# A change to a kernel

A Trainium2 kernel in raw Bass. Each change is traced through the code before it is run; then its result is given, and at the end why.

## The inputs

From the reference program:

~~~python
kernel_name = 'mk_xattn_ffn_d2_seqx_r8_d462a8'
~~~

The reference program's inputs, by name, type and shape:

~~~text
x: float32 [16, 128, 128]
ctx_1024: float32 [16, 128, 128]
L0_xattn_WQ: float32 [128, 128]
L0_xattn_WK: float32 [128, 128]
L0_xattn_WV: float32 [128, 128]
L0_xattn_WO: float32 [128, 128]
L0_xattn_bO: float32 [128]
L0_ffn_rw1: float32 [128, 128]
L0_ffn_rb1: float32 [128]
L0_ffn_rw2: float32 [128, 8]
L0_ffn_rb2: float32 [8]
L0_ffn_ew1: float32 [8, 128, 256]
L0_ffn_eb1: float32 [8, 256]
L0_ffn_ew2: float32 [8, 256, 128]
L0_ffn_eb2: float32 [8, 128]
L1_xattn_Wq: float32 [128, 128]
L1_xattn_bq: float32 [128]
L1_xattn_Wk: float32 [128, 128]
L1_xattn_bk: float32 [128]
L1_xattn_Wv: float32 [128, 128]
L1_xattn_bv: float32 [128]
L1_xattn_Wo: float32 [128, 128]
L1_xattn_bo: float32 [128]
L1_ffn_sim_matrix: float32 [128, 16]
L1_ffn_gates: float32 [16]
L1_ffn_q_proj: float32 [16, 128, 128]
L1_ffn_k_proj: float32 [16, 128, 128]
L1_ffn_v_proj: float32 [16, 128, 128]
L1_ffn_o_proj: float32 [16, 128, 128]
~~~

## The kernel

This version passes the check below. Parts that the changes do not touch are left out, as marked.

~~~python
import concourse.bass as bass
from concourse import mybir
from contextlib import ExitStack
import numpy as np
F32, F32R, BF16, U32 = mybir.dt.float32, mybir.dt.float32r, mybir.dt.bfloat16, mybir.dt.uint32
ALU = mybir.AluOpType
ACT = mybir.ActivationFunctionType
AX = mybir.AxisListType
B, S, D = 16, 128, 128
H, HD = 16, 8
KD = 4
QUADS, PER = 4, 4
SLOTS = 32
NEGMAX = 24
E0, H0 = 8, 256
HC = H0 // 128
E1 = 16
G, GT = 4, 4
GW = GT * S
EPS = 1e-5
TINY = 1e-24
SCALE = HD ** -0.5
SCALE1 = D ** -0.5
def r2(ap):
    return ap.bitcast(F32)
class Core:
    def __init__(self, nc, ctx):
        self.nc, self.ctx, self.phases = nc, ctx, 0
        self.bank = [ctx.enter_context(nc.psum_tensor(f"bank{i}", [128, 512], F32)) for i in range(8)]
        self.rooms, self.ew_place, self.proj_place = ExitStack(), ExitStack(), ExitStack()
        self.x = self.sb("x_res", [128, B, D])
    def sb(self, name, shape, dt=F32):
        return self.ctx.enter_context(self.nc.sbuf_tensor(name, shape, dt))
    def room(self):
        self.rooms.close()
        return lambda *what: self.at(self.rooms, *what)
    def at(self, stack, name, shape, dt=F32):
        return stack.enter_context(self.nc.sbuf_tensor(f"{name}_{self.phases}", shape, dt))
    def sem(self, name):
        one = self.nc.alloc_semaphore(name=name)
        self.sems.append(one)
        return one
    def phase(self, build, a):
        self.sems = []
        self.phases += 1
        PASSED.append(self.sem(f"passed{self.phases}"))
        build(self.nc, self, a)
        self.nc.clear_and_free_semaphores(self.sems)
        self.nc.all_engine_barrier()
def chain(eng, sem):
    count = [0]
    def link(ins):
        count[0] += 1
        ins.then_inc(sem, 1)
        eng.wait_ge(sem, count[0])
    return link
PASSED = []
def stand(eng, sem, value):
    eng.wait_ge(sem, value)
    eng.sem_inc(PASSED[-1], 1)
def setup(nc, k, a):
    sb, sem = k.sb, k.sem
    k.ident = sb("ident", [128, 128])
    k.identr = sb("identr", [128, 128], F32R)
    k.identb = sb("identb", [128, 128], BF16)
    k.mask1 = sb("mask1", [128, S])
    k.mask_qk = sb("mask_qk", [128, PER, S], BF16)
    k.ones = sb("ones", [128, 128])
    k.iota = sb("iota", [128, E1])
    k.sel0 = sb("sel0", [128, E0, 128], F32R)
    k.sel1 = sb("sel1", [128, E1, 128], F32R)
    k.mhalf = sb("mhalf", [128, B])
    k.rope = sb("rope", [128, 2, HD])
    k.wq, k.wkv, k.wo, k.bo = [], [], [], []
    everywhere = lambda name: a[name].partition_broadcast(128)
    loads = [(k.x[:], a["x"]), (k.ident[:], a["c_ident"]), (k.mask1[:], a["c_mask"]),
             (k.iota[:], a["c_iota"]), (k.rope[:], a["c_rope"])]
    for n in range(2):
        k.wq.append(sb(f"wq{n}", [128, 128]))
        k.wkv.append(sb(f"wkv{n}", [128, 256]))
        k.wo.append(sb(f"wo{n}", [128, 128]))
        k.bo.append(sb(f"bo{n}", [128, 128]))
    k.bq = sb("bq", [128, 128])
    k.bkv = sb("bkv", [128, 256])
    k.sim = sb("sim", [128, E1])
    k.gates = sb("gates", [128, E1])
    own = [[(k.wq[n][:], a[f"wqT{n}"]), (k.wkv[n][:, 0:128], a[f"wkT{n}"]), (k.wkv[n][:, 128:256], a[f"wvT{n}"]),
            (k.wo[n][:], a[f"woT{n}"]), (k.bo[n][:], everywhere(f"bo{n}"))] for n in range(2)]
    loads += own[0]
    k.rw1 = sb("rw1", [128, 128])
    k.rb1 = sb("rb1", [128, 1])
    k.rw2 = sb("rw2", [128, E0])
    k.rb2 = sb("rb2", [128, E0])
    k.eb1 = sb("eb1", [128, E0, HC])
    k.eb2 = sb("eb2", [128, D])
    k.sn = sb("sn", [128, E1])
    k.sig = sb("sig", [128, E1])
    k.sq, k.nrm = sb("sim_sq", [128, E1]), sb("sim_nrm", [128, 2, E1])
    k.xn = sb("xn", [128, 2, D])
    k.xnT = sb("xnT", [128, 2, S])
    k.stat = sb("stat", [128, 2, 6])
    k.mv = sb("mv", [128, 2, 2])
    k.rstd = sb("rstd", [128, 2, 1])
    k.on = sb("on", [128, 2, D])
    k.ot = sb("ot", [128, 2, S])
    proj_o = sb("proj_o", [128, E1, 128])
    k.p1 = [k.at(k.proj_place, f"proj{n}", [128, E1, 128]) for n in range(3)] + [proj_o]
    k.ew1 = k.at(k.ew_place, "ew1", [128, E0, H0])
    k.ew2 = k.at(k.ew_place, "ew2", [128, E0, HC, D])
    later = [[(k.rw1[:], a["rw1"]), (k.rb1[:], a["rb1"]), (k.rw2[:], a["rw2"]), (k.rb2[:], everywhere("rb2")),
              (k.ew1[:], a["ew1"]), (k.eb1[:], a["eb1"]), (k.ew2[:], a["ew2"]),
              (k.eb2[0:E0, :], a["eb2"]), (k.eb2[E0:2 * E0, :], a["eb2"]),
              (k.sim[:], a["sim"]), (k.gates[:], everywhere("gates")),
              (k.bq[:], everywhere("bq")), (k.bkv[:, 0:128], everywhere("bk")),
              (k.bkv[:, 128:256], everywhere("bv"))] + own[1],
             [(k.p1[n][:], a[f"proj{n}"]) for n in range(4)]]
    k.weights_in = [nc.alloc_semaphore(name=f"weights_in{n}") for n in range(2)]
    k.weight_loads = [len(group) for group in later]
    attention_room(k)
    s_load, s_pool, s_c, s_z = sem("setup_load"), sem("setup_pool"), sem("setup_dve"), sem("zeroed")
    with nc.Block() as block:
        @block.sync
        def _(sp):
            for dst, src in loads:
                sp.dma_start(dst, src).then_inc(s_load, 16)
            sp.wait_ge(s_load, 16 * len(loads))
            for group, done in zip(later, k.weights_in):
                for dst, src in group:
                    sp.dma_start(dst, src).then_inc(done, 16)
        @block.gpsimd
        def _(pool):
            zero_pads(pool, k, s_z)
            pool.memset(k.ones[:], 1.0).then_inc(s_pool, 1)
            pool.memset(k.mhalf[:], -0.5).then_inc(s_pool, 1)
            pool.wait_ge(s_pool, 2)
        @block.vector
        def _(dve):
            zero_apart(dve, k.kexp + k.q2exp)
            dve.wait_ge(s_load, 16 * len(loads))
            dve.tensor_copy(k.identr[:], k.ident[:]).then_inc(s_c, 1)
            dve.tensor_copy(k.identb[:], k.ident[:]).then_inc(s_c, 1)
            dve.tensor_copy(k.mask_qk[:], k.mask1[:].unsqueeze(1).broadcast_to([128, PER, S])).then_inc(s_c, 1)
            dve.wait_ge(s_c, 3)
def zero_pads(pool, k, done):
    for n in range(2):
        pool.memset(r2(k.kpad[n][:]), 0.0).then_inc(done, 1)
        pool.memset(r2(k.qpad[n][:]), 0.0).then_inc(done, 1)
        pool.memset(k.vaug[n][:], 0.0).then_inc(done, 1)
    pool.wait_ge(done, 6)
    for n in range(2):
        pool.memset(r2(k.kpad[n][:, :, NEGMAX:NEGMAX + 2]), 1.0).then_inc(done, 1)
        pool.memset(k.vaug[n][:, :, HD], 1.0).then_inc(done, 1)
    pool.wait_ge(done, 10)
def zero_apart(eng, which):
    for apart in which:
        eng.memset(r2(apart[:]), 0.0)
def attention_room(k):
    sb = k.room()
    k.kpad = [sb(f"kpad{n}", [128, H, SLOTS], F32R) for n in range(2)]
    k.qpad = [sb(f"qpad{n}", [128, H, SLOTS], F32R) for n in range(2)]
    k.kexp = [sb(f"kexp{n}", [128, QUADS, PER, S], F32R) for n in range(2)]
    k.q2exp = [sb(f"q2exp{n}", [128, QUADS, PER, S], F32R) for n in range(2)]
    k.vaug = [sb(f"vaug{n}", [128, H, SLOTS]) for n in range(2)]
    k.ctxc = sb("ctxc", [128, 2, S])
    k.qraw = sb("qraw", [128, 2, D])
    k.kvraw = sb("kvraw", [128, 2, 2 * D])
    k.pve = sb("pve", [128, 2, QUADS * S])
    k.rt = sb("rope_tmp", [128, 2, 2, D])
    k.kd = [sb(f"kd{n}", [128, QUADS, S], F32R) for n in range(KD)]
    k.q1 = [sb(f"q1{n}", [128, QUADS, S], F32R) for n in range(2)]
    k.q2 = [sb(f"q2{n}", [128, QUADS, S], F32R) for n in range(2)]
    k.pt = [sb(f"pt{n}", [128, PER, S]) for n in range(QUADS)]
    k.negm = sb("negm", [128, 2, H])
    k.rden = sb("rden", [128, 2, H])
def ffn_room(k, n):
    k.rooms.close()
    k.ew_place.close()
    if n:
        k.proj_place.close()
        k.p1l = [k.at(k.proj_place, f"proj_low{m}", [128, E1, 128], F32R) for m in range(3)]
    else:
        k.ew1l = k.at(k.ew_place, "ew1_low", [128, E0, H0], F32R)
        k.ew2l = k.at(k.ew_place, "ew2_low", [128, E0, HC, D], F32R)
    sb = k.room()
    k.tn, k.tT = sb("t", [128, B, D]), sb("tT", [128, B, S])
    k.stat16, k.mv16, k.rstd16 = sb("stat16", [128, B, 6]), sb("mv16", [128, B, 2]), sb("rstd16", [128, B])
    k.wT, k.wpad = sb("wT", [128, B * S], F32R), sb("wpad", [128, B, 128], F32R)
    k.lg, k.ex, k.sel, k.tmp, k.best = (sb(s, [128, B, E1]) for s in ("logits", "ex", "chosen", "tmp", "best"))
    k.top, k.rn = sb("top", [128, 3, B]), sb("rn", [128, 2, B])
    k.hs, k.hw = ([sb(f"{s}{m}", [128, GW]) for m in range(2)] for s in ("hs", "hw"))
    k.zh, k.zl = ([sb(f"{s}{m}", [128, GW], F32R) for m in range(4)] for s in ("z_high", "z_low"))
    k.yT = sb("yT", [128, GW])
    if n:
        k.p1h = [sb(f"proj_high{m}", [128, E1, 128], F32R) for m in range(3)]
        k.oT, k.pT, k.vt, k.probs = (sb(s, [128, GW]) for s in ("oT", "probsT", "v_rows", "probs"))
        k.qkv = [sb(f"qkv{m}", [128, GW]) for m in range(3)]
        k.nm4 = sb("nm4", [128, 3 * GT])
    else:
        k.ew1h, k.ew2h = sb("ew1_high", [128, E0, H0], F32R), sb("ew2_high", [128, E0, HC, D], F32R)
        k.th, k.tl = sb("tT_high", [128, B, S], F32R), sb("tT_low", [128, B, S], F32R)
        k.silu = sb("router_silu", [128, G, GW])
def attention(nc, k, a, n):
    rope = n == 1
    if n:
        attention_room(k)
        s_z = k.sem("zeroed_again")
        with nc.Block() as block:
            @block.gpsimd
            def _(pool):
                zero_pads(pool, k, s_z)
                zero_apart(pool, k.q2exp[1:])
            @block.vector
            def _(dve):
                zero_apart(dve, k.kexp + k.q2exp[:1])
                dve.wait_ge(k.weights_in[0], 16 * k.weight_loads[0])
    ctxT = a["ctxT"]
    IN, TK, TQ, SC, ST, PV = k.bank[0], k.bank[1], k.bank[2], k.bank[3:5], k.bank[5:7], k.bank[7]
    sem = lambda s: k.sem(f"L{n}_{s}")
    (xn_r, kv_r, kvc_r, xt_r, xtc_r, q_r, qc_r, kpad_r, ktr_r, kd_r, qpad_r, qtr_r, q1_r, vaug_r,
     s_r, max_r, slot_r, rez_r, q2tr_r, q2_r, st_r, exp_r, prob_r, pv_r, pvc_r, otr_r, on_r, ot_r, otc_r, op_r,
     res_r, var_r, rstd_r, kspin_r, khi_r, qspin_r, qhi_r, den_r, slot0_r, stat_r, bias_r, bo_r, qbias_r) = map(sem, (
        "xn", "kv", "kv_copied", "xT", "xT_copied", "q", "q_copied", "kpad", "k_turned", "kd",
        "qpad", "q_turned", "q1", "vaug", "scores", "max", "slots", "rezeroed", "q2_turned", "q2",
        "scoresT", "exp", "probs", "pv", "pv_copied", "pv_turned", "o", "oT", "oT_copied", "outproj",
        "residual", "var", "rstd", "k_spun", "k_high", "q_spun", "q_high", "den", "slot0", "stat", "k_bias", "x_bias", "q_bias"))
    kexp_r = [sem(f"kexp{m}") for m in range(2)]
    ctx_in = [sem(f"ctx_in{m}") for m in range(2)]
    q2exp_r = [sem(f"q2exp{m}") for m in range(2)]
    if n:
        prob_r = exp_r
    def early(b, by=2):
        return isinstance(b, int) and b < by
    def steps(eng, step):
        for b in range(-1, KD):
            step(b, b % KD)
        with eng.Fori(1, B // KD - 1) as i:
            for m in range(KD):
                step(i * KD + m, m)
        for b in range(B - KD, B + 2):
            step(b, b % KD)
    def isin(b):
        return not isinstance(b, int) or 0 <= b < B
    with nc.Block() as block:
        @block.sync
        def _(sp):
            def load_ctx(b, par):
                if not early(b):
                    stand(sp, kv_r, b - 1)
                sp.dma_start(k.ctxc[:, par, :], ctxT[:, bass.ds(b * S, S)]).then_inc(ctx_in[par], 16)
            def apart(dst, src, done):
                for j in range(PER):
                    rows = slice(SLOTS * j, SLOTS * (j + 1))
                    sp.dma_start(r2(dst[rows, :, j, :]), r2(src[rows, :, :])).then_inc(done, 16)
            def step(b, m):
                par, p, pp = m % 2, b + 1, 1 - m % 2
                if isin(b + 2):
                    load_ctx(b + 2, par)
                if isin(p):
                    stand(sp, kd_r, p + 1)
                    if not early(p):
                        sp.wait_ge(s_r, QUADS * (p - 1))
                    apart(k.kexp[pp], k.kd[(m + 1) % KD], kexp_r[pp])
                if isin(b):
                    stand(sp, q2_r, b + 1)
                    if not early(b):
                        sp.wait_ge(st_r, QUADS * (b - 1))
                    apart(k.q2exp[par], k.q2[par], q2exp_r[par])
            load_ctx(0, 0)
            steps(sp, step)
        @block.gpsimd
        def _(pool):
            def step(b, m):
                par, p, pp, s = m % 2, b + 1, 1 - m % 2, b - 1
                if isin(p + 1):
                    rstd(pool, k, p + 1, par, var_r, rstd_r)
                if isin(s):
                    stand(pool, q2tr_r, s + 1)
                    pool.memset(r2(k.qpad[pp][:, :, NEGMAX:NEGMAX + 2]), 0.0).then_inc(rez_r, 1)
                if isin(b):
                    if not early(b):
                        stand(pool, pv_r, QUADS * (b - 1))
                    heads = lambda t: t.rearrange("p (h d) -> p h d", d=HD)
                    v = heads(k.kvraw[:, par, D:2 * D])
                    if rope:
                        pool.tensor_tensor(k.vaug[par][:, :, 0:HD], v, heads(k.bkv[:, D:2 * D]), ALU.add).then_inc(vaug_r, 1)
                    else:
                        pool.tensor_copy(k.vaug[par][:, :, 0:HD], v).then_inc(vaug_r, 1)
                    pool.wait_ge(xn_r, b + 1)
                    pool.tensor_tensor(tile_of(k.x, b), tile_of(k.x, b), k.bo[n][:], ALU.add).then_inc(bo_r, 1)
                if isin(p):
                    stand(pool, qc_r, p + 1)
                    if isin(s):
                        stand(pool, rez_r, s + 1)
                    src = k.qraw[:, pp, :]
                    if rope:
                        pool.tensor_tensor(src, src, k.bq[:], ALU.add).then_inc(qbias_r, 1)
                        pool.wait_ge(qbias_r, p + 1)
                        src = spin(pool, k, src, 1, qspin_r, 4 * p)
                    split(pool, k.qpad[pp], src, (0, 1), 2, qhi_r, p, qpad_r)
                if isin(s) and n == 0:
                    for q in range(QUADS):
                        stand(pool, exp_r, QUADS * s + q + 1)
                        pool.affine_select(out=k.pt[q][:], in_=k.pt[q][:], compare_op=ALU.is_ge, fill=0.0, base=0,
                                           pattern=[[0, PER], [1, S]], channel_multiplier=-1).then_inc(prob_r, 1)
            rstd(pool, k, 0, 0, var_r, rstd_r)
            steps(pool, step)
        @block.scalar
        def _(act):
            def exps(s, quads):
                for q in quads:
                    act.wait_ge(st_r, QUADS * s + q + 1)
                    if not early(s, 1):
                        act.wait_ge(pv_r, QUADS * (s - 1) + q + 1)
                    act.activation(k.pt[q][:], ST[q % 2][:], ACT.Exp, scale=SCALE).then_inc(exp_r, 1)
            def step(b, m):
                par, p, pp, s, t = m % 2, b + 1, 1 - m % 2, b - 1, b - 2
                if isin(p):
                    act.wait_ge(kv_r, p + 1)
                    act.wait_ge(xt_r, p + 1)
                    if not early(p):
                        act.wait_ge(kpad_r, 2 * (p - 1))
                        act.wait_ge(vaug_r, p - 1)
                    act.activation(k.kvraw[:, pp, :], IN[:, 0:256], ACT.Copy).then_inc(kvc_r, 1)
                    if not early(p):
                        act.wait_ge(q_r, p - 1)
                    act.activation(k.xnT[:, pp, :], IN[:, 384:512], ACT.Copy).then_inc(xtc_r, 1)
                if isin(t):
                    act.wait_ge(pv_r, QUADS * (t + 1))
                    if not early(t):
                        act.wait_ge(otr_r, t - 1)
                    act.activation(k.pve[:, par, :], PV[:], ACT.Copy).then_inc(pvc_r, 1)
                if isin(p):
                    act.wait_ge(q_r, p + 1)
                    if not early(p):
                        act.wait_ge(qpad_r, 2 * (p - 1))
                    act.activation(k.qraw[:, pp, :], IN[:, 256:384], ACT.Copy).then_inc(qc_r, 1)
                    act.wait_ge(ktr_r, p + 1)
                    if not early(p, KD):
                        act.wait_ge(st_r, QUADS * (p - KD + 1))
                        act.wait_ge(kexp_r[pp], 32 * (p - pp))
                    act.activation(k.kd[(m + 1) % KD][:], TK[:], ACT.Copy).then_inc(kd_r, 1)
                if isin(s):
                    exps(s, (0, 1))
                if isin(t):
                    act.wait_ge(ot_r, t + 1)
                    if not early(t):
                        act.wait_ge(op_r, t - 1)
                    act.activation(k.ot[:, par, :], IN[:, 0:128], ACT.Copy).then_inc(otc_r, 1)
                if isin(s):
                    exps(s, (2, 3))
                if isin(b):
                    act.wait_ge(q2tr_r, b + 1)
                    if not early(b):
                        act.wait_ge(q2exp_r[par], 32 * (b - par))
                    act.activation(k.q2[par][:], TK[:], ACT.Copy).then_inc(q2_r, 1)
                if isin(p):
                    act.wait_ge(qtr_r, p + 1)
                    if not early(p):
                        act.wait_ge(s_r, QUADS * (p - 1))
                    act.activation(k.q1[pp][:], TQ[:], ACT.Copy).then_inc(q1_r, 1)
            steps(act, step)
        @block.vector
        def _(dve):
            def maxima(b, par, quads):
                for q in quads:
                    dve.wait_ge(s_r, QUADS * b + q + 1)
                    dve.tensor_reduce(k.negm[:, par, PER * q:PER * q + PER],
                                      SC[q % 2][:].rearrange("p (h s) -> p h s", s=S), AX.X, ALU.max,
                                      negate=True).then_inc(max_r, 1)
            def step(b, m):
                par, p, pp, t = m % 2, b + 1, 1 - m % 2, b - 2
                if isin(p + 1):
                    moments(dve, k, p + 1, par, stat_r, var_r)
                if isin(p):
                    if not early(p):
                        dve.wait_ge(ktr_r, p - 1)
                    dve.wait_ge(kvc_r, p + 1)
                    src = k.kvraw[:, pp, 0:D]
                    if rope:
                        dve.tensor_tensor(src, src, k.bkv[:, 0:D], ALU.add).then_inc(bias_r, 1)
                        dve.wait_ge(bias_r, p + 1)
                        src = spin(dve, k, src, 0, kspin_r, 4 * p)
                    split(dve, k.kpad[pp], src, (0, 2), 1, khi_r, p, kpad_r)
                if isin(b):
                    maxima(b, par, (0, 1))
                if isin(t):
                    dve.wait_ge(otr_r, t + 1)
                    pv = TQ[:].rearrange("p (h d) -> p h d", d=SLOTS)
                    dve.reciprocal(k.rden[:, par, :], pv[:, :, HD]).then_inc(den_r, 1)
                    dve.wait_ge(den_r, t + 1)
                    if not early(t):
                        dve.wait_ge(ot_r, t - 1)
                    dve.tensor_tensor(k.on[:, par, :].rearrange("p (h d) -> p h d", d=HD), pv[:, :, 0:HD],
                                      k.rden[:, par, :].unsqueeze(2).broadcast_to([128, H, HD]), ALU.mult).then_inc(on_r, 1)
                if isin(b):
                    maxima(b, par, (2, 3))
                    dve.wait_ge(max_r, QUADS * (b + 1))
                    dve.wait_ge(qtr_r, b + 1)
                    slot = k.qpad[par][:, :, NEGMAX:NEGMAX + 2]
                    dve.tensor_copy(slot[:, :, 0], k.negm[:, par, :]).then_inc(slot0_r, 1)
                    dve.wait_ge(slot0_r, b + 1)
                    dve.tensor_tensor(slot[:, :, 1], k.negm[:, par, :], r2(slot[:, :, 0]), ALU.subtract)\
                       .then_inc(slot_r, 1)
                if isin(p + 1):
                    normed(dve, k, p + 1, par, k.xn[:, par, :], rstd_r, xn_r, xt_r, b + 1)
                if isin(t):
                    dve.wait_ge(op_r, t + 1)
                    dve.wait_ge(bo_r, t + 1)
                    xt = tile_of(k.x, t)
                    dve.tensor_tensor(xt, IN[:, 128:256], xt, ALU.add).then_inc(res_r, 1)
            norm(dve, k, 0, 0, k.xn[:, 0, :], stat_r, var_r, rstd_r, xn_r, None, 0)
            steps(dve, step)
        @block.tensor
        def _(pe):
            def step(b, m):
                par, p, pp, s, t = m % 2, b + 1, 1 - m % 2, b - 1, b - 2
                def pass1(quads):
                    for q in quads:
                        if not early(QUADS * b + q):
                            pe.wait_ge(max_r, QUADS * b + q - 1)
                        if n == 0:
                            pe.matmul(SC[q % 2][:], k.identb[:], k.mask_qk[:], start=True, stop=False,
                                      skip_group_check=True)
                        pe.matmul(SC[q % 2][:], k.q1[par][:, q, :], k.kexp[par][:, q, :, :], start=n == 1,
                                  stop=True, skip_group_check=n == 0).then_inc(s_r, 1)
                def pass2(quads):
                    for q in quads:
                        if not early(QUADS * s + q):
                            pe.wait_ge(exp_r, QUADS * s + q - 1)
                        pe.matmul(ST[q % 2][:], k.kd[(m - 1) % KD][:, q, :], k.q2exp[pp][:, q, :, :], start=True,
                                  stop=True).then_inc(st_r, 1)
                if isin(p):
                    pe.wait_ge(ctx_in[pp], 8 * (p - pp) + 16)
                    if not early(p, 1):
                        pe.wait_ge(qc_r, p)
                    if not early(t, 1):
                        pe.wait_ge(res_r, t)
                    pe.matmul(IN[:, 0:256], k.ctxc[:, pp, :], k.wkv[n][:], start=True, stop=True).then_inc(kv_r, 1)
                    pe.wait_ge(xn_r, p + 1)
                    pe.transpose(IN[:, 384:512], k.xn[:, pp, :], k.ident[:]).then_inc(xt_r, 1)
                if isin(t):
                    pe.wait_ge(vaug_r, t + 1)
                    if not early(t, 1):
                        pe.wait_ge(pvc_r, t)
                    for q in range(QUADS):
                        pe.wait_ge(prob_r, QUADS * t + q + 1)
                        for j in range(PER):
                            mm = pe.matmul(PV[SLOTS * j:SLOTS * (j + 1), q * S:q * S + S],
                                           k.vaug[par][:, PER * q + j, :], k.pt[q][:, j, :], start=True, stop=True)
                        mm.then_inc(pv_r, 1)
                if isin(b):
                    pe.wait_ge(kexp_r[par], 32 * (b - par) + 64)
                    pe.wait_ge(q1_r, b + 1)
                    pass1((0, 1))
                if isin(p):
                    pe.wait_ge(kvc_r, p + 1)
# ... lines 457 to 499 left out
            steps(pe, step)
def turn(pe, bank, pad, identr, done):
    for q in range(QUADS):
        mm = pe.matmul(bank[:, q * S:q * S + S], pad[:, PER * q:PER * q + PER, :], identr[:], start=True, stop=True)
    mm.then_inc(done, 1)
def split(eng, pad, src, hi, lo, first, count, done):
    s3 = src.rearrange("p (h d) -> p h d", d=HD)
    at = lambda n: pad[:, :, n * HD:n * HD + HD]
    slots = pad[:].rearrange("p h (s d) -> p h s d", d=HD)[:, :, hi[0]:hi[1] + 1:hi[1] - hi[0], :]
    eng.tensor_copy(slots, s3.unsqueeze(2).broadcast_to([128, H, 2, HD])).then_inc(first, 1)
    stand(eng, first, count + 1)
    eng.tensor_tensor(at(lo), s3, r2(at(hi[0])), ALU.subtract).then_inc(done, 2)
def spin(eng, k, src, which, sem, count):
    t1, t2 = k.rt[:, which, 0, :], k.rt[:, which, 1, :]
    v = lambda x: x.rearrange("p (h d) -> p h d", d=HD)
    half = HD // 2
    cos = k.rope[:, 0:1, :].broadcast_to([128, H, HD])
    sin = k.rope[:, 1:2, :]
    eng.tensor_tensor(v(t1), v(src), cos, ALU.mult).then_inc(sem, 1)
    eng.tensor_tensor(v(t2)[:, :, 0:half], v(src)[:, :, half:HD], sin[:, :, 0:half].broadcast_to([128, H, half]),
                      ALU.mult).then_inc(sem, 1)
    eng.tensor_tensor(v(t2)[:, :, half:HD], v(src)[:, :, 0:half], sin[:, :, half:HD].broadcast_to([128, H, half]),
                      ALU.mult).then_inc(sem, 1)
    eng.wait_ge(sem, count + 3)
# ... lines 524 to 526 left out
def tile_of(t, b):
    return t[:, b, :] if isinstance(b, int) else t[:, bass.ds(b, 1), :].rearrange("p a d -> p (a d)")
def rstd(pool, k, b, par, var_r, rstd_r):
    stand(pool, var_r, b + 1)
    pool.tensor_scalar(k.rstd[:, par, :], k.mv[:, par, 1:2], EPS, None, ALU.add).then_inc(rstd_r, 1)
    pool.wait_ge(rstd_r, 2 * b + 1)
    pool.tensor_tensor(k.rstd[:, par, :], k.rstd[:, par, :], k.mhalf[:, 0:1], ALU.pow).then_inc(rstd_r, 1)
def moments(dve, k, b, par, stat_r, var_r):
    dve.bn_stats(k.stat[:, par, :], tile_of(k.x, b)).then_inc(stat_r, 1)
    stand(dve, stat_r, b + 1)
    dve.bn_aggr(k.mv[:, par, :], k.stat[:, par, :]).then_inc(var_r, 1)
def normed(dve, k, b, par, out, rstd_r, xn_r, used, used_at):
    dve.wait_ge(rstd_r, 2 * (b + 1))
    if used is not None and not (isinstance(b, int) and b < 2):
        dve.wait_ge(used, used_at)
    dve.tensor_scalar(out, tile_of(k.x, b), k.mv[:, par, 0:1], k.rstd[:, par, :],
                      ALU.subtract, ALU.mult).then_inc(xn_r, 1)
def norm(dve, k, b, par, out, stat_r, var_r, rstd_r, xn_r, used, used_at):
    moments(dve, k, b, par, stat_r, var_r)
    normed(dve, k, b, par, out, rstd_r, xn_r, used, used_at)
def after(eng, sem, value):
    if not (isinstance(value, int) and value <= 0):
        eng.wait_ge(sem, value)
def halves(k, n):
    return list(zip(k.p1[0:3], k.p1h, k.p1l)) if n else [(k.ew1, k.ew1h, k.ew1l), (k.ew2, k.ew2h, k.ew2l)]
def route(nc, k, n):
    ffn_room(k, n)
# ... lines 554 to 559 left out
    E = E1 if n else E0
    TR, HR, LG = k.bank[0:4], k.bank[4:6], k.bank[6]
    group = lambda t, g: t[:, g * GT:(g + 1) * GT, :]
    flat = lambda t: t.rearrange("p t s -> p (t s)")
    wide = lambda x: x.unsqueeze(2).broadcast_to([128, B, E])
# ... lines 565 to 567 left out
    with nc.Block() as block:
        @block.gpsimd
        def _(pool):
            link = chain(pool, pchain_r)
            pool.memset(r2(k.wpad[:]), 0.0).then_inc(pad_r, 1)
            rows = lambda first: k.ident[:, first:first + E].unsqueeze(2).broadcast_to([128, E, 128])
            pool.wait_ge(pad_r, 1)
            SEL = k.sel1 if n else k.sel0
            pool.tensor_tensor(SEL[:], rows(0), rows(E), ALU.add).then_inc(sel_r, 1)
            pool.wait_ge(sel_r, 1)
            pool.wait_ge(mv_r, B)
            var = k.mv16[:, :, 1]
            link(pool.tensor_scalar(k.rstd16[:], var, EPS, None, ALU.add))
            pool.tensor_tensor(k.rstd16[:], k.rstd16[:], k.mhalf[:], ALU.pow).then_inc(rstd_r, 1)
            pool.wait_ge(rstd_r, 1)
            if n:
                r = k.rn[:, 0, :]
                link(pool.tensor_tensor(r, k.rstd16[:], k.rstd16[:], ALU.mult))
                link(pool.tensor_tensor(r, r, var, ALU.mult))
                link(pool.tensor_scalar(r, r, float(D), TINY, ALU.mult, ALU.max))
                pool.tensor_tensor(r, r, k.mhalf[:], ALU.pow).then_inc(rn_r, 1)
                pool.wait_ge(n2c_r, 1)
                link(pool.tensor_tensor(k.nrm[:, 1, :], k.nrm[:, 0, :], k.mhalf[:, 0:E1], ALU.pow))
                pool.tensor_tensor(k.sn[:], k.sim[:], k.nrm[:, 1, :], ALU.mult).then_inc(sn_r, 1)
            for g in range(G):
                if n == 0:
                    pool.wait_ge(t_r, GT * (g + 1))
                    pool.tensor_tensor(group(k.x, g), group(k.x, g), group(k.tn, g), ALU.add).then_inc(kept_r, 1)
            for i, (whole, high, low) in enumerate(weights):
                pool.wait_ge(high_r, i + 1)
                pool.tensor_tensor(low[:], whole[:], r2(high[:]), ALU.subtract).then_inc(low_r, 1)
            if n == 0:
                for g in range(G):
                    pool.wait_ge(th_r, g + 1)
                    pool.tensor_tensor(group(k.tl, g), group(k.tT, g), r2(group(k.th, g)), ALU.subtract).then_inc(tl_r, 1)
        @block.vector
        def _(dve):
            if n:
                dve.wait_ge(k.weights_in[0], 16 * k.weight_loads[0])
                dve.tensor_tensor(k.sq[:], k.sim[:], k.sim[:], ALU.mult).then_inc(sq_r, 1)
            for b in range(B):
# ... lines 609 to 668 left out
        def _(act):
            act.wait_ge(k.weights_in[n], 16 * k.weight_loads[n])
            for whole, high, _ in weights:
                act.activation(high[:], whole[:], ACT.Copy).then_inc(high_r, 1)
            if n:
                act.wait_ge(sq_r, 1)
                act.activation(k.sig[:], k.gates[:], ACT.Exp, scale=-1.0).then_inc(gate_r, 1)
            for g in range(G):
                act.wait_ge(tt_r, GT * (g + 1))
                act.activation(flat(group(k.tT, g)), TR[g][:], ACT.Copy).then_inc(ttc_r, 1)
            if n == 0:
                for g in range(G):
                    act.wait_ge(hr_r, g + 1)
                    act.activation(k.silu[:, g, :], HR[g % 2][:], ACT.Silu, bias=k.rb1[:]).then_inc(hrc_r, 1)
                for g in range(G):
                    act.activation(flat(group(k.th, g)), TR[g][:], ACT.Copy).then_inc(th_r, 1)
            act.wait_ge(for_exp, 1)
            act.activation(ex, ex, ACT.Exp).then_inc(exped, 1)
            for g in range(0, G, 2):
                act.wait_ge(turned, g + 1)
                act.activation(k.wT[:, g * GW:(g + 1) * GW], TR[g][:], ACT.Copy).then_inc(out_r, 1)
        @block.tensor
        def _(pe):
            def logits(g):
                for t in range(GT):
                    b = g * GT + t
                    rows = k.silu[:, g, t * S:(t + 1) * S] if n == 0 else k.tT[:, b, :]
                    pe.wait_ge(hrc_r if n == 0 else ttc_r, g + 1)
                    if n:
                        pe.wait_ge(sn_r, 1)
                    pe.matmul(LG[:, b * E:(b + 1) * E], rows, k.sn[:] if n else k.rw2[:], start=True, stop=True)\
                      .then_inc(lg_r, 1)
            if n:
                pe.wait_ge(sq_r, 1)
                pe.matmul(LG[:, 0:E1], k.ones[:], k.sq[:], start=True, stop=True).then_inc(n2_r, 1)
            for g in range(G):
                for t in range(GT):
                    b = g * GT + t
                    pe.wait_ge(t_r, b + 1)
                    pe.transpose(TR[g][:, t * S:t * S + S], k.tn[:, b, :], k.ident[:]).then_inc(tt_r, 1)
            for g in range(G):
                if n == 0:
                    pe.wait_ge(ttc_r, g + 1)
                    after(pe, hrc_r, g - 1)
                    pe.matmul(HR[g % 2][:], k.rw1[:], flat(group(k.tT, g)), start=True, stop=True).then_inc(hr_r, 1)
                if g:
                    logits(g - 1)
            logits(G - 1)
            pe.wait_ge(wpad_r, 1)
            if n == 0:
                pe.wait_ge(th_r, G)
            for g in range(G):
                for t in range(GT):
                    mm = pe.matmul(TR[g][:, t * S:t * S + S], k.wpad[:, g * GT + t, :], k.identr[:],
                                   start=True, stop=True)
                mm.then_inc(turned, 1)
ATTEND_PE, ATTEND_DVE, ATTEND_ACT = (3, 9, 12), (6, 10, 14), (6, 8, 11)
OUT_PE, OUT_AT, ADD_AT = 1, 1, 2
def three(pe, out, w, x, first, last):
    (wh, wl), (xh, xl) = w, x
    pe.matmul(out, wh, xh, start=first, stop=False)
    pe.matmul(out, wl, xh, start=False, stop=False)
    return pe.matmul(out, wh, xl, start=False, stop=last)
def experts0(nc, k):
    sem = lambda s: k.sem(f"X0_{s}")
    WB, U, Y, T = k.bank[0:2], k.bank[2:4], k.bank[4], k.bank[5]
    wb_r, u_r, silu_r, hw_r, high_r, low_r, down_r, y_r, yc_r, yt_r, res_r = map(sem, (
        "wB", "up", "silu", "weighted", "high", "low", "down", "y", "y_copied", "yT", "residual"))
    N = E0 * HC
    LAG, Z = 4, 4
    def groups(eng, body):
        body(0)
        with eng.Fori(1, G) as g:
            body(g)
        body(G)
    with nc.Block() as block:
        def low(eng, v):
            eng.tensor_tensor(k.zl[v % Z][:], k.hw[v % 2][:], r2(k.zh[v % Z][:]), ALU.subtract).then_inc(low_r, 1)
        @block.gpsimd
        def _(pool):
            with pool.Fori(0, G) as g:
                for v in range(N):
                    u = g * N + v
                    pool.wait_ge(high_r, u + 1)
                    low(pool, v)
        @block.vector
        def _(dve):
            def body(g):
                for v in range(N):
                    u = g * N + v
                    if v == LAG + 4 and not (isinstance(g, int) and g == 0):
                        dve.wait_ge(yt_r, g)
                        xg = k.x[:, bass.ds((g - 1) * GT, GT), :]
                        dve.tensor_tensor(xg, T[:].rearrange("p (t d) -> p t d", d=D), xg, ALU.add).then_inc(res_r, 1)
                    if isinstance(g, int) and g == G:
                        continue
                    e, c = v // HC, v % HC
                    if c == 0:
                        after(dve, wb_r, g * E0 + e + 1)
                    after(dve, silu_r, u + 1)
                    after(dve, low_r, u - 1)
                    dve.tensor_tensor(k.hw[c][:], k.hs[c][:], WB[e % 2][:], ALU.mult).then_inc(hw_r, 1)
            groups(dve, body)
        @block.scalar
        def _(act):
            def body(g):
                def high(u, v):
                    if isinstance(g, int) and u < 0:
                        return
                    act.wait_ge(hw_r, u + 1)
                    after(act, down_r, u + 1 - Z)
                    act.activation(k.zh[v % Z][:], k.hw[v % 2][:], ACT.Copy).then_inc(high_r, 1)
                for v in range(N):
                    u = g * N + v
                    if v == LAG and not (isinstance(g, int) and g == 0):
                        act.wait_ge(y_r, g)
                        act.activation(k.yT[:], Y[:], ACT.Copy).then_inc(yc_r, 1)
                    if not (isinstance(g, int) and g == G):
                        e, c = v // HC, v % HC
                        after(act, u_r, u + 1)
                        after(act, hw_r, u - 1)
                        act.activation(k.hs[c][:], U[c][:], ACT.Silu, bias=k.eb1[:, e, c:c + 1]).then_inc(silu_r, 1)
                    if not (isinstance(g, int) and g == G and v):
                        high(u - 1, (v - 1) % N)
            groups(act, body)
        @block.tensor
        def _(pe):
            def body(g):
                first, end = isinstance(g, int) and g == 0, isinstance(g, int) and g == G
                def down(v, u):
                    e, c = v // HC, v % HC
                    if v == 0:
                        if not first:
                            stand(pe, yc_r, g)
                        pe.matmul(Y[:], k.eb2[0:2 * E0, :], r2(k.wT[0:2 * E0, bass.ds(g * GW, GW)]), start=True, stop=False)
                    pe.wait_ge(low_r, u + 1)
                    three(pe, Y[:], (k.ew2h[:, e, c, :], k.ew2l[:, e, c, :]), (k.zh[v % Z][:], k.zl[v % Z][:]),
                          False, v == N - 1).then_inc(down_r, 1)
                for v in range(N):
                    u = g * N + v
                    e, c = v // HC, v % HC
                    if not end:
                        if c == 0:
                            after(pe, hw_r, u - 2)
                            pe.matmul(WB[e % 2][:], k.sel0[:, e, :], k.wT[:, bass.ds(g * GW, GW)], start=True,
                                      stop=True).then_inc(wb_r, 1)
                        after(pe, silu_r, u - 1)
                        at = slice(c * 128, (c + 1) * 128)
                        three(pe, U[c][:], (k.ew1h[:, e, at], k.ew1l[:, e, at]),
                              (k.th[:, bass.ds(g * GT, GT), :], k.tl[:, bass.ds(g * GT, GT), :]), True, True)\
                            .then_inc(u_r, 1)
                    if v < LAG and not first:
                        down(N - LAG + v, u - LAG)
                        if v == LAG - 1:
                            pe.wait_ge(down_r, g * N)
                            pe.sem_inc(y_r, 1)
                    if v >= LAG and not end:
                        down(v - LAG, u - LAG)
                    if v == LAG + 2 and not first:
                        pe.wait_ge(yc_r, g)
                        after(pe, res_r, g - 1)
                        for t in range(GT):
                            mm = pe.transpose(T[:, t * S:t * S + S], k.yT[:, t * S:t * S + S], k.ident[:])
                        mm.then_inc(yt_r, 1)
            groups(pe, body)
def experts1(nc, k, a):
    sem = lambda s: k.sem(f"X1_{s}")
    QKV, WB, A, M, O = k.bank[0:3], k.bank[3:5], k.bank[5], k.bank[6], k.bank[7]
# ... lines 837 to 841 left out
    N, Z = E1, 4
    with nc.Block() as block:
        @block.sync
        def _(sp):
            with sp.Fori(0, G) as g:
                stand(sp, put_r, g + 1)
                sp.dma_start(a["out"][:, bass.ds(g * GT, GT), :], k.x[:, bass.ds(g * GT, GT), :]).then_inc(sent_r, 16)
            sp.wait_ge(sent_r, 16 * G)
        @block.gpsimd
        def _(pool):
            with pool.Fori(0, G) as g:
                for e in range(N):
                    pool.wait_ge(high_r, g * N + e + 1)
                    pool.tensor_tensor(k.zl[e % Z][:], k.hw[e % 2][:], r2(k.zh[e % Z][:]), ALU.subtract).then_inc(low_r, 1)
        @block.vector
        def _(dve):
            def add(g):
                dve.wait_ge(out_r, g + 1)
                xg = k.x[:, bass.ds(g * GT, GT), :]
                dve.tensor_tensor(xg, A[:].rearrange("p (t d) -> p t d", d=D), xg, ALU.add).then_inc(put_r, 1)
            def attend(g, stage):
                if stage == 0:
                    dve.wait_ge(s_r, g + 1)
                    dve.tensor_reduce(k.nm4[:, 0:GT], A[:].rearrange("p (t s) -> p t s", s=S), AX.X, ALU.max,
                                      negate=True).then_inc(max_r, 1)
                    dve.wait_ge(max_r, g + 1)
                    dve.tensor_scalar(k.nm4[:, 0:GT], k.nm4[:, 0:GT], SCALE1, None, ALU.mult).then_inc(nms_r, 1)
                if stage == 1:
                    dve.wait_ge(exp_r, GT * (g + 1))
                    dve.reciprocal(k.nm4[:, 2 * GT:3 * GT], k.nm4[:, GT:2 * GT]).then_inc(sum_r, 1)
                    dve.wait_ge(sum_r, g + 1)
                    p3 = k.probs[:].rearrange("p (t s) -> p t s", s=S)
                    dve.tensor_tensor(p3, p3, k.nm4[:, 2 * GT:3 * GT].unsqueeze(2).broadcast_to([128, GT, S]), ALU.mult)\
                       .then_inc(p_r, 1)
                if stage == 2:
                    dve.wait_ge(o_r, g + 1)
                    dve.tensor_copy(k.oT[:], A[:]).then_inc(oc_r, 1)
            def body(g):
                for e in range(N):
                    if g != G:
                        v = g * N + e
                        dve.wait_ge(wb_r, v + 1)
                        after(dve, low_r, v - 1)
                        src = k.tT[:, bass.ds(g * GT, GT), :].rearrange("p t s -> p (t s)")
                        dve.tensor_tensor(k.hw[e % 2][:], src, WB[e % 2][:], ALU.mult).then_inc(z_r, 1)
                    if g != 0:
                        if e == ADD_AT and g != 1:
                            add(g - 2)
                        if e in ATTEND_DVE:
                            attend(g - 1, ATTEND_DVE.index(e))
                if g == 0:
                    return
                dve.wait_ge(oc_r, g)
                for e in range(N):
                    v = (g - 1) * N + e
                    dve.wait_ge(owb_r, v + 1)
                    after(dve, oused_r, v - 1)
                    dve.tensor_tensor(k.hs[e % 2][:], k.oT[:], WB[e % 2][:], ALU.mult).then_inc(oz_r, 1)
            for g in range(G + 1):
                body(g)
            add(G - 1)
        @block.scalar
        def _(act):
            def attend(g, stage):
                if stage == 0:
                    act.wait_ge(vn_r, g + 1)
                    act.activation(k.vt[:], M[:], ACT.Copy).then_inc(vnc_r, 1)
                if stage == 1:
                    act.wait_ge(nms_r, g + 1)
                    for t in range(GT):
                        act.activation(k.probs[:, t * S:t * S + S], A[:, t * S:t * S + S], ACT.Exp, scale=SCALE1,
                                       bias=k.nm4[:, t:t + 1], accum_out=k.nm4[:, GT + t:GT + t + 1]).then_inc(exp_r, 1)
                if stage == 2:
                    act.wait_ge(pt_r, g + 1)
                    act.activation(k.pT[:], M[:], ACT.Copy).then_inc(ptc_r, 1)
            def out(g):
                act.wait_ge(oT_r, g + 1)
                act.activation(k.yT[:], O[:], ACT.Copy).then_inc(oTc_r, 1)
            def body(g):
                for e in range(N):
                    if g != G:
                        v = g * N + e
                        act.wait_ge(z_r, v + 1)
                        after(act, used_r, v + 1 - Z)
                        act.activation(k.zh[e % Z][:], k.hw[e % 2][:], ACT.Copy).then_inc(high_r, 1)
                    if g != 0:
                        if e == OUT_AT and g != 1:
                            out(g - 2)
                        if e in ATTEND_ACT:
                            attend(g - 1, ATTEND_ACT.index(e))
                if g != G:
                    act.wait_ge(qkv_r, g + 1)
                    after(act, o_r, g)
                    for n in range(3):
                        act.activation(k.qkv[n][:], QKV[n][:], ACT.Copy).then_inc(qkvc_r, 1)
            for g in range(G + 1):
                body(g)
            out(G - 1)
        @block.tensor
        def _(pe):
            tile = lambda x, t: x[:, t * S:t * S + S]
            def weights(bank, e, g, done):
                pe.matmul(bank[:], k.sel1[:, e, :], k.wT[:, bass.ds(g * GW, GW)], start=True, stop=True).then_inc(done, 1)
            def qkv_weights(g, e):
                if e >= 2 or g < 2:
                    after(pe, z_r, g * N + e - 1)
                weights(WB[e % 2], e, g, wb_r)
# ... lines 949 to 969 left out
            def out(g):
                pe.wait_ge(oTc_r, g + 1)
                for t in range(GT):
                    mm = pe.transpose(tile(A, t), tile(k.yT, t), k.ident[:])
                mm.then_inc(out_r, 1)
            def body(g):
                def o_weights(e):
                    if e >= 2:
                        pe.wait_ge(oz_r, (g - 1) * N + e - 1)
                    elif g != G:
                        pe.wait_ge(z_r, g * N + N - 1 + e)
                    else:
                        pe.wait_ge(oz_r, (g - 1) * N - 1 + e)
                    weights(WB[e % 2], e, g - 1, owb_r)
# ... lines 984 to 988 left out
                for e in range(N):
                    if g != G:
# ... lines 991 to 996 left out
                        pe.wait_ge(low_r, v + 1)
                        for bank, high, low in zip(QKV, k.p1h, k.p1l):
                            mm = three(pe, bank[:], (high[:, e, :], low[:, e, :]), (k.zh[e % Z][:], k.zl[e % Z][:]),
                                       e == 0, e == N - 1)
                        mm.then_inc(used_r, 1)
                    if g != 0:
                        if e == OUT_PE and g != 1:
                            out(g - 2)
                        if e in ATTEND_PE:
# ... lines 1006 to 1029 left out
def store(nc, k, a):
    s_out = k.sem("out")
    with nc.Block() as block:
        @block.sync
        def _(sp):
            for done, count in zip(k.weights_in, k.weight_loads):
                sp.wait_ge(done, 16 * count)
            sp.dma_start(a["out"], k.x[:]).then_inc(s_out, 16)
            sp.wait_ge(s_out, 16)
STAGES = [[lambda nc, k, a: attention(nc, k, a, 0)],
          [lambda nc, k, a: route(nc, k, 0), lambda nc, k, a: experts0(nc, k)],
          [lambda nc, k, a: attention(nc, k, a, 1)],
          [lambda nc, k, a: route(nc, k, 1), lambda nc, k, a: experts1(nc, k, a)]]
PHASES = sum(STAGES, [])
def program(nc, a):
    with ExitStack() as ctx:
        k = Core(nc, ctx)
        k.phase(setup, a)
        for p in PHASES:
            k.phase(p, a)
        if PHASES[-1] is not STAGES[-1][-1]:
            k.phase(store, a)
        for place in (k.rooms, k.ew_place, k.proj_place):
            place.close()
def host(inputs):
    f = lambda x: np.ascontiguousarray(np.asarray(x))
    i = {n: np.asarray(v) for n, v in inputs.items()}
    o = {"x": i["x"].transpose(1, 0, 2), "ctxT": i["ctx_1024"].transpose(2, 0, 1).reshape(D, B * S)}
    for n, (q, kk, v, w, bo) in enumerate((("L0_xattn_WQ", "L0_xattn_WK", "L0_xattn_WV", "L0_xattn_WO", "L0_xattn_bO"),
# ... lines 1059 to 1063 left out
    o["rb1"] = o["rb1"].reshape(D, 1)
    o["rb2"] = i["L0_ffn_rb2"].reshape(E0)
    o["ew1"] = o["ew1"].transpose(1, 0, 2)
    o["eb1"] = o["eb1"].reshape(E0, HC, 128).transpose(2, 0, 1)
    o["ew2"] = o["ew2"].reshape(E0, HC, 128, D).transpose(2, 0, 1, 3)
    o["sim"], o["gates"] = i["L1_ffn_sim_matrix"], i["L1_ffn_gates"]
    for n, p in enumerate("qkvo"):
        o[f"proj{n}"] = i[f"L1_ffn_{p}_proj"].transpose(1, 0, 2)
    o["c_ident"] = np.eye(128, dtype=np.float32)
    o["c_iota"] = np.tile(E1 - np.arange(E1, dtype=np.float32), (128, 1))
    ang = 2.0 * np.outer(np.arange(S), 1.0 / 10000.0 ** (np.arange(0, HD, 2) / HD))
    cos, sin = np.cos(ang), np.sin(ang)
    o["c_rope"] = np.stack([np.concatenate([cos, cos], 1), np.concatenate([-sin, sin], 1)], 1).astype(np.float32)
    qk = np.where(np.tril(np.ones((S, S), bool)), 0.0, -1e30).astype(np.float32)
    o["c_mask"] = qk
    return {n: f(v) for n, v in o.items()}
def kernel(**inputs):
    import concourse.bacc as bacc
    from concourse.bass_utils import run_bass_kernel_spmd
    nc = bacc.Bacc("TRN2", target_bir_lowering=False, num_devices=1)
    arrays = host(inputs)
    a = {n: nc.dram_tensor(f"in_{n}", v.shape, mybir.dt.from_np(v.dtype), kind="ExternalInput").ap()
         for n, v in arrays.items()}
    a["out"] = nc.dram_tensor("out_y", (S, B, D), F32, kind="ExternalOutput").ap()
    program(nc, a)
    r = run_bass_kernel_spmd(nc, [{f"in_{n}": v for n, v in arrays.items()}], core_ids=[0])
    return r.results[0]["out_y"].transpose(1, 0, 2)
~~~

## The check

Each version is built for the chip and then run in the instruction-level simulator with its race detector on. The run must end, and the outputs must be finite and agree with the reference within bounds. A version can fail by a data race, a semaphore race, a deadlock, NaN or inf, wrong values, a read of memory that it has not written, or a refusal by the build. The simulator fills memory that was never written with NaN and refuses most reads of bytes that still belong to an earlier tile. The race detector takes semaphore waits and drains, with what follows from them, as order. Queue order serves between TensorE's matmuls and transposes, except in the row-tile case below; on another engine it does not order a compute instruction's write after an earlier compute instruction's read, whatever the distance. It also counts as data races, when nothing orders them, two engines on one PSUM bank and 32-partition quadrant, reads included; two matmuls from different row tiles of one tiling mode into one bank and quadrant; and two Pool instructions in which different Q7 cores both read or both write the same 16 partitions, the cores being counted from each operand's start partition. A wait on an engine's compute instruction covers its earlier compute instructions. Most reads of SBUF or PSUM bytes last written under another tensor's name are refused, padding included.

## Change 1, to the kernel above

~~~diff
--- before.py
+++ after.py
@@ -116,6 +116,10 @@
              [(k.p1[n][:], a[f"proj{n}"]) for n in range(4)]]
     k.weights_in = [nc.alloc_semaphore(name=f"weights_in{n}") for n in range(2)]
     k.weight_loads = [len(group) for group in later]
+    large = [one for one in later[0] if np.prod(one[0].shape[1:]) >= E0 * 128]
+    small = [(dst, src, k.weights_in[0]) for dst, src in later[0] if all(dst is not one[0] for one in large)]
+    one_each = [[(dst, src, k.weights_in[0])] for dst, src in large] + [[(dst, src, k.weights_in[1])] for dst, src in later[1]]
+    k.load_at = dict(zip((0, 1, 2, 3, B - 4, B - 3, B - 2), [small] + one_each))
     attention_room(k)
     s_load, s_pool, s_c, s_z = sem("setup_load"), sem("setup_pool"), sem("setup_dve"), sem("zeroed")
     with nc.Block() as block:
@@ -124,9 +128,6 @@
             for dst, src in loads:
                 sp.dma_start(dst, src).then_inc(s_load, 16)
             sp.wait_ge(s_load, 16 * len(loads))
-            for group, done in zip(later, k.weights_in):
-                for dst, src in group:
-                    sp.dma_start(dst, src).then_inc(done, 16)
         @block.gpsimd
         def _(pool):
             zero_pads(pool, k, s_z)
@@ -253,6 +254,9 @@
                     sp.dma_start(r2(dst[rows, :, j, :]), r2(src[rows, :, :])).then_inc(done, 16)
             def step(b, m):
                 par, p, pp = m % 2, b + 1, 1 - m % 2
+                if n == 0 and isinstance(b, int):
+                    for dst, src, done in k.load_at.get(b, ()):
+                        sp.dma_start(dst, src).then_inc(done, 16)
                 if isin(b + 2):
                     load_ctx(b + 2, par)
                 if isin(p):
~~~

### Trace

1. The diff, in order.
 - Hunk 1 (setup): host-side lists `large`, `small`, `one_each` and the dictionary `k.load_at`, keyed 0, 1, 2, 3, B-4, B-3, B-2. No buffer is added.
 - Hunk 2 (setup, sync): removes the loop that issued every `later` DMA with `then_inc(done, 16)`.
 - Hunk 3 (attention, sync `step`): issues the entries of `k.load_at` when `n == 0` and `b` is an int. It touches the weight buffers and `k.weights_in[0]`, `k.weights_in[1]`.

2. Does the size test pick what the names say? The threshold is E0 * 128 = 1024 elements. `ew1` has 8*256 = 2048 and `ew2` has 8*2*128 = 2048. Next largest are `rw1`, `bq`, the two `bkv` halves and `own[1]`, at 128 each. The `eb2` slices also give 128 and `eb1` gives 16. So `large` has 2 entries. `dst is not one[0]` compares the very AP objects held in the same tuples, so `small` gets the others.

3. Does `zip` drop anything? `later[0]` has rw1, rb1, rw2, rb2, ew1, eb1, ew2, eb2 twice, sim, gates, bq, bk, bv: 14, plus 5 of `own[1]`, 19 in all. `small` has 17. `one_each` has 2 + 4 = 6 lists, so `[small] + one_each` has 7 entries against 7 keys (0, 1, 2, 3, 12, 13, 14). Nothing is lost.

4. Is every key reached exactly once? `steps` calls `range(-1, KD)`: b = -1, 0, 1, 2, 3. The middle is `Fori(1, 3)` with b = i*4+m, covering 4 to 11; `isinstance(b, int)` is false there, so nothing is issued. The tail is `range(12, 18)`: 12 to 17. Keys 0..3 and 12, 13, 14 each occur once as ints. At b = -1, 15, 16 and 17 `get` returns `()`. In attention 1, `n == 0` is false, so there is no second issue.

5. Semaphore totals. `weights_in[0]` gets 17 + 1 (b=1, ew1) + 1 (b=2, ew2) = 19 increments of 16 = 304. `k.weight_loads[0]` is 19, and the waits ask for 304. `weights_in[1]` gets proj0 at b=3 and proj1..3 at b=12, 13, 14: 64, against 16*4. Several DMAs share one semaphore, which the Trainium skill's DMA page warns about for intermediate values; each printed wait asks for the whole total, reachable only when every load has landed.

6. Are these semaphores cleared with increments in flight? They come from `nc.alloc_semaphore`, not `k.sem`, so `self.sems` omits them and `clear_and_free_semaphores(self.sems)` leaves them alone at the end of attention 0.

7. Does anything read the moved data early? With n = 0, attention uses `wq[0]`, `wkv[0]`, `wo[0]`, `bo[0]`, from `own[0]` in `loads`, still awaited in setup. `k.bkv` and `k.bq` are read only under `rope`, false here. Lines 457 to 499 are left out; the verdict does not rest on them. The setup compute touches ident, identr, identb, mask1, mask_qk, ones, mhalf, `kexp`, `q2exp` and the pads only.

8. First consumers. Route 0 ACT begins with `act.wait_ge(k.weights_in[n], 16 * k.weight_loads[n])`, value 304. PE reads `rw1` after `ttc_r`, incremented by ACT after that wait; `rw2` follows `hrc_r`, likewise. Pool reads `ew1`/`ew2` after `high_r`. `eb1`, `eb2` come in experts0, past the barrier. Route 1 ACT waits 64 on `weights_in[1]` before any proj read. The DVE lines of route are partly left out.

9. Are the destinations live and disjoint at the new issue points? `ew1`, `ew2` live in `ew_place`, first closed in `ffn_room`, after attention 0. Could the low halves placed there meet a late DMA write? `low[:]` is written after `high_r`, hence after 304. `proj0..2` are in `proj_place`, first closed at n = 1; there the low writes follow `high_r`, after 64. `proj_o` is permanent. A proj3 load still running in route 0 or experts0 therefore overlaps no other tensor. No earlier printed access touches these destinations, so no WAR edge is missing.

10. Neighbours on the sync queue. The added DMAs carry no wait and precede `load_ctx`. They can delay ctx, kexp or q2exp traffic but not cycle: consumers wait on `ctx_in`, `kexp_r` and `q2exp_r`, whose counts are unchanged. Setup's `sp.wait_ge(s_load, ...)` remains. Operands are the same HBM-to-SBUF copies, without cast, on the same queue.

11. Weighing. Counts, keys, lifetimes and waits all close. The riskiest new access is the `ew1`/`ew2` load issued within attention 0 and landing perhaps in route 0, where its room is reused; ACT's wait for 304 closes it. The forecast is a pass.

Verdict before the run: it passes the check (chance of passing: 93 in 100).

### Result

The version passed the check.

## Why change 1 passed

A near version deadlocked:

~~~text
DeadlockException: Deadlock detected!
simulate(): machine quiescent with 59 timeline(s) still parked — deadlock:
  core 0 I-3071: parked on SemWait { wait: SyncWait { sync_type: semaphore, id: 124, ant_name: Some("R0_w_high"), wait_mode: sem_ge_imm, wait_value: Some(1), wait_reg: None }, receive_overhead_ns: 35 }
  core 0 I-3151: parked on SemWait { wait: SyncWait { sync_type: semaphore, id: 116, ant_name: Some("R0_logits"), wait_mode: sem_ge_imm, wait_value: Some(16), wait_reg: None }, receive_overhead_ns: 7 }
[cut]
~~~

From that version to this one:

~~~diff
--- before.py
+++ after.py
@@ -117,5 +117,5 @@
     k.weights_in = [nc.alloc_semaphore(name=f"weights_in{n}") for n in range(2)]
     k.weight_loads = [len(group) for group in later]
-    large = [one for one in later[0] if one[0].shape[-1] * one[0].shape[1] >= E0 * 128]
+    large = [one for one in later[0] if np.prod(one[0].shape[1:]) >= E0 * 128]
     small = [(dst, src, k.weights_in[0]) for dst, src in later[0] if all(dst is not one[0] for one in large)]
     one_each = [[(dst, src, k.weights_in[0])] for dst, src in large] + [[(dst, src, k.weights_in[1])] for dst, src in later[1]]
~~~

The easiest place to break is the pairing `zip((0, 1, 2, 3, B - 4, B - 3, B - 2), [small] + one_each)`. By Python's own rule, `zip` stops at the shorter list, so any load list past the seventh is never issued. `np.prod(one[0].shape[1:]) >= E0 * 128` keeps the count at seven: only `ew1` and `ew2`, 2048 elements per partition each, reach 1024. That gives `small` with 17 loads, two single loads and four `proj` loads. All 19 loads of `later[0]` bring `k.weights_in[0]` to 304.

The near version tested `one[0].shape[-1] * one[0].shape[1]`. For a two-dimensional `[128, 128]` destination these are the same axis, so 128 * 128 = 16384 passes. Both `eb2` slices, `rw1`, `bq`, both `bkv` halves and the five of `own[1]` then count as large: 13 large, 6 small. Eighteen lists met seven keys. Only 6 + 6 = 12 loads reached `k.weights_in[0]`, 192 against the 304 that ACT awaits in route 0.

ACT therefore never increments `high_r`. The message shows a wait for `R0_w_high` at 1, likely Pool's `pool.wait_ge(high_r, i + 1)`, and one for `R0_logits` at 16. The logits need copies that ACT makes after the same wait. The ACT entry itself is not in the printed part.

On a chip. No chip run of this version is shown, and a pass in the simulator leaves that open.

The trace in hindsight. The forecast was right. Step 3 decided it, resting on step 2: 2 large, 17 small, 7 lists against 7 keys. Step 5 turned that into 304 and 64, and step 4 showed every key reached once. Step 7 touched left-out lines and said so without resting on them. Step 8 notes that route's DVE lines are partly unseen. Its `weights` list is also assigned outside the printed lines; `halves` shows the likely content. The pass settles, for the simulator, the doubts of steps 7 to 9 over early reads and reused rooms.

To carry over. When a list of DMA loads is split by a size test and zipped to fixed issue points, count the lists against the keys and sum the increments against each waited total. Evaluate the test on two-dimensional shapes too, where `shape[1]` and `shape[-1]` are the same axis.
